# A change to a kernel

A Trainium2 kernel in raw Bass. Each change is traced through the code before it is run; then its result is given, and at the end why.

## The inputs

From the reference program:

~~~python
kernel_name = 'mk_gnn_resnorm_d4_gnn_r16_0a25a1'
~~~

The reference program's inputs, by name, type and shape:

~~~text
x: float32 [3125, 256]
src: int32 [53125]
dst: int32 [53125]
edge_type_3: int32 [53125]
edge_type_8: int32 [53125]
edge_weight: float32 [53125]
node_type_4: int32 [3125]
L0_gnn_W: float32 [256, 256]
L0_gnn_M: float32 [256, 256]
L1_gnn_W0: float32 [256, 256]
L1_gnn_al0: float32 [4, 64]
L1_gnn_ar0: float32 [4, 64]
L1_gnn_b0: float32 [256]
L1_gnn_W1: float32 [256, 256]
L1_gnn_al1: float32 [4, 64]
L1_gnn_ar1: float32 [4, 64]
L1_gnn_b1: float32 [256]
L2_gnn_W_Q: float32 [3, 4, 8, 32, 32]
L2_gnn_W_K: float32 [3, 4, 8, 32, 32]
L2_gnn_W_V: float32 [3, 4, 8, 32, 32]
L2_gnn_W_E: float32 [3, 3, 8, 32, 32]
L2_gnn_mu: float32 [3, 8, 3]
L2_gnn_Wo: float32 [3, 256, 256]
L2_gnn_bo: float32 [3, 256]
L2_gnn_ln1_g: float32 [3, 256]
L2_gnn_ln1_b: float32 [3, 256]
L2_gnn_ln2_g: float32 [3, 256]
L2_gnn_ln2_b: float32 [3, 256]
L2_gnn_w1: float32 [3, 256, 1024]
L2_gnn_b1: float32 [3, 1024]
L2_gnn_w2: float32 [3, 1024, 256]
L2_gnn_b2: float32 [3, 256]
L2_gnn_out_g: float32 [256]
L2_gnn_out_b: float32 [256]
L3_gnn_weight: float32 [8, 8192]
~~~

## The kernel

This version passes the check below. Parts that the changes do not touch are left out, as marked.

~~~python
from collections import namedtuple
from contextlib import ExitStack, contextmanager
import numpy as np
import concourse.bass as bass
from concourse import mybir
F32 = mybir.dt.float32
BF16 = mybir.dt.bfloat16
I32 = mybir.dt.int32
ALU = mybir.AluOpType
ACT = mybir.ActivationFunctionType
AX = mybir.AxisListType
P = 128
# ... lines 13 to 57 left out
    def wait(self, at=None):
# ... lines 59 to 74 left out
def build(nc, io):
# ... lines 76 to 155 left out
    with ExitStack() as sorting:
# ... lines 157 to 280 left out
        with stage() as s:
# ... lines 282 to 326 left out
            py = s.ps("py", [P, 512])
# ... lines 328 to 332 left out
            s_w, s_xt, s_xe, s_py, s_pw, s_ey, s_ew, s_ti, s_tz, s_tr, s_tt, s_ab = (
# ... lines 334 to 336 left out
            with nc.Block() as blk:
# ... lines 338 to 369 left out
                def _(e):
# ... lines 371 to 388 left out
                    def rows(u):
# ... lines 390 to 393 left out
                        last.then_inc(s_xt, 1)
# ... lines 395 to 431 left out
                def _(e):
# ... lines 433 to 455 left out
                    def columns(u):
                        e.wait_ge(s_xt, u + 1)
# ... lines 458 to 597 left out
    def order(text):
        return [(x[0], int(x[1:] or 0)) for x in text.split()]
# ... lines 600 to 603 left out
    def attend(Qs, heads, row, at_k, idx, table, scratch, lay, plus=None):
# ... lines 605 to 618 left out
        with stage() as s:
# ... lines 620 to 663 left out
            with nc.Block() as blk:
# ... lines 665 to 674 left out
                def _(e):
                    for w in range(nw):
                        for q in range(quads(w)):
                            if dots and w >= RW - 1:
                                e.wait_ge(s_pp, (w + 3 - RW) * NU + QU * (q + 1))
                            elif w >= RW:
# ... lines 681 to 691 left out
                def _(e):
# ... lines 693 to 742 left out
                    def agg(w, n):
# ... lines 744 to 749 left out
                        elif n % QU == 0:
# ... lines 751 to 760 left out
                    for r in range(nw + 2):
                        for kind, p in order_t:
                            if kind == "l" and r + 1 < nw:
                                tn = tiles(r + 1)
                            elif kind == "Q" and 0 < r < nw and p < quads(r):
                                qrows(r, tl, p)
                            elif kind == "h" and 0 < r < nw:
                                qhalf(r, tl, p)
                            elif kind == "n" and r + 1 < nw:
                                qhalf(r + 1, tn, p)
                            elif kind == "G" and r >= 2:
# ... lines 772 to 774 left out
                            elif kind == "C" and 0 < r <= nw:
# ... lines 776 to 837 left out
                def _(e):
                    C, M = Link(e, s_d), Link(e, s_ma)
# ... lines 840 to 842 left out
                    C.do(nc.vector.memset(inF[:, :, :], -BIG))
                    C.do(nc.vector.memset(inR[:, :, :], -BIG))
                    C.wait()
                    c_base, c_per, m_per = C.n, 11, 2
# ... lines 847 to 877 left out
                    def D1(w):
                        C.base, C.n = c_base + w * c_per, 0
                        e.wait_ge(s_T1, w + 1)
                        C.do(nc.vector.tensor_tensor_scan(F, pen[:, w, 0:P], sc_t, -BIG, ALU.add, ALU.max))
                        C.do(nc.vector.tensor_tensor_scan(R[:, ::-1], pen[:, w, 1:P + 1][:, ::-1], sc_t[:, ::-1], -BIG,
                                                          ALU.add, ALU.max))
                    def D2(w):
                        C.wait()
                        C.do(nc.vector.transpose(at_c(inF, 2), two(FR[:, P - 1:P + 31])))
                        C.do(nc.vector.transpose(at_c(inR, 2), two(FR[:, P:P + 32])))
                        C.wait(3)
                        C.do(nc.vector.tensor_tensor_scan(flat(outF[:, :, :]), link[:, w, :], flat(inF[:, :, :]), -BIG,
                                                          ALU.add, ALU.max))
                        C.wait(4)
                        C.do(nc.vector.tensor_tensor_scan(flat(outR[:, :, :])[:, ::-1], link[:, w, :][:, ::-1],
                                                          flat(inR[:, :, :])[:, ::-1], -BIG, ALU.add, ALU.max))
                        C.wait(5)
                        C.do(nc.vector.transpose(two(colF[:, :]), at_c(outF, 1)))
                        C.wait(6)
                        C.do(nc.vector.transpose(two(colR[:, :]), at_c(outR, 3)))
                        C.do(nc.vector.tensor_copy(inF[:, :, 0], outF[:, :, 2 * WC]))
                        C.wait(7)
                        C.do(nc.vector.tensor_tensor_scan(F, pen[:, w, 0:P], sc_t, colF[:, 0:1], ALU.add, ALU.max))
                        C.do(nc.vector.tensor_tensor(dg[:, :], outF[:, :, 1], outR[:, :, 2], ALU.subtract))
                    def D3(w):
                        C.wait(10)
                        nc.vector.tensor_tensor_scan(R[:, ::-1], pen[:, w, 1:P + 1][:, ::-1], F[:, ::-1], colR[:, 0:1],
                                                     ALU.add, ALU.max).then_inc(s_max, 1)
                        C.wait(11)
# ... lines 907 to 910 left out
                        assert C.n == c_per, C.n
# ... lines 912 to 936 left out
                    for r in range(nw + 2):
                        b = r - 2
                        for kind, p in order_v:
                            if kind == "s" and r < nw:
                                dot(r, p)
                            elif kind == "R" and r < nw:
                                red(r, p)
                            elif kind == "L" and r < nw:
                                leaky(r)
                            elif kind == "B" and r < T:
                                residual(r)
                            elif kind == "D" and 0 < r <= nw:
                                (D1, D2, D3)[p - 1](r - 1)
                            elif kind == "W" and b >= 0 and p < quads(b):
                                weigh(b, 4 * p, 4 * p + (2 if dots and p == NQ - 1 else 4)).then_inc(s_m, 1)
                            elif kind == "P" and b >= 1:
                                add(b - 1, tl, p)
                            elif kind == "t" and b >= 0:
                                tl = tiles(b)
                                rescale(b, tl)
                            elif kind == "A" and b >= 0 and p < count(b):
# ... lines 958 to 1234 left out
        ok = lambda t: 0 <= t < T
# ... lines 1236 to 1391 left out
    def dense_stage(l, nxt, Qs=None, idx8_i=None, w_s=None, lay=None, lo_s=None, tile_=None):
        front, end = l is not None, nxt is None
        split = not end
        with stage() as s:
            steps_ = range(-1 if front else -2, T + 11)
            ok = lambda t: 0 <= t < T
            tail = [s.ps(f"tail{k}", [P, 512]) for k in range(4)]
            s_v, s_xm, s_f, s_xt, s_gm, s_kv, s_q, s_h, s_z, s_q0 = (s.sem(n) for n in (
                "v", "xm", "f", "xt", "gm", "kv", "q", "h", "z", "q0"))
            s_sq = s.sem("sq")
            if front:
# ... lines 1403 to 1419 left out
                NG = 4 if end else 2
# ... lines 1421 to 1423 left out
                (s_wo, s_gb, s_w1, s_w2, s_n, s_ta, s_xa, s_b, s_hb, s_pb, s_va, s_rc, s_l1, s_r1, s_tc, s_xc, s_d, s_ge, s_e,
# ... lines 1425 to 1433 left out
            if not end:
                W = s.sb("W", [P, HALVES, NT, KW]) if split else s.sb("W", [P, HD, KW])
# ... lines 1436 to 1440 left out
                room = (X[:, :, :].rearrange("p t d -> p (t d)") if front else s.sb("room", [P, 26 * D])[:, :])
                if split:
# ... lines 1443 to 1454 left out
                if split:
                    po = tail
                    pt = (pac[:, D:2 * D] if front else s.ps("pt", [P, 512])[:, 0:D])
# ... lines 1458 to 1469 left out
            def kinds(u):
                k = [n for n, d in enumerate((1, 5, 6, 7) if end else (1, 5)) if ok(u - d)]
                return (k[0], k[-1] + 1) if k else (0, 0)
            if front:
# ... lines 1474 to 1479 left out
            with nc.Block() as blk:
                @blk.sync
                def _(e):
# ... lines 1483 to 1486 left out
                    if front:
# ... lines 1488 to 1501 left out
                        for k, name in ((6, "out_g"), (7, "out_b")):
                            if end:
                                e.dma_start(rows[:, k, :], io["L2_gnn_" + name].unsqueeze(0).to_broadcast([P, D])).then_inc(s_g2, 16)
                    if not end:
                        for t in range(NT) if not front else ():
                            e.dma_start(WK[t * HW:(t + 1) * HW, :, :],
                                        io["L2_gnn_W_K"][nxt, t, :, :, :].rearrange("h d x -> d h x")).then_inc(s_wp, 16)
                        for t in range(NE) if not front else ():
# ... lines 1510 to 1514 left out
                        for t in range(NT):
                            for name, a in (("W_Q", 0), ("W_V", HW)):
                                if split:
# ... lines 1518 to 1533 left out
                    if not front:
# ... lines 1535 to 1542 left out
                                    ).then_inc(s_mk[t % 4], 16)
                    if split:
                        for t in range(3):
                            types(t)
                        e.wait_ge(s_wt, 2)
                        for t in range(NT):
                            e.dma_start(fold_d[t, :, :, :].rearrange("h d y -> d h y"), fold[t * HW:(t + 1) * HW, :, :]).then_inc(s_fo, 16)
                        e.wait_ge(s_fo, 16 * NT)
                        for t in range(NT):
                            e.dma_start(W[:, :, t, 2 * HW:KW], fold_d[t, :, :, :].rearrange("(k c) d y -> (c d) k y", k=HALVES)
                                        ).then_inc(s_fi, 16)
                    for t in range(T):
                        if split and t + 3 < T:
                            types(t + 3)
                        if not front and t % 5 == 0:
                            e.wait_ge(s_h, t + 5)
                            e.dma_start(keep_x[:, t * D:(t + 5) * D], H[:, t:t + 5, :].rearrange("p t d -> p (t d)")).then_inc(s_kx, 16)
                        if not end:
                            o = tab_kv.rearrange("(s t p) c -> p s t c", s=NE, p=P)[:, :, t, :]
                            w = kv[:, t % 2, 1:, :, :].rearrange("p c h x -> p c (h x)")
                            e.wait_ge(s_kv, len(po) * (t + 1))
                            v = kv[:, t % 2, :, :, :].rearrange("p c h x -> p (c h x)")[:, D:D + W8]
                            e.dma_start(o[:, :, 0:W8], bc(v, 1, NE)).then_inc(s_o[t % 2], 16)
                            e.dma_start(o[:, :, W8:W8 + D], w[:, 1:, :]).then_inc(s_o[t % 2], 16)
                            if front and t % KT == KT - 1:
                                e.wait_ge(s_h, t + 1)
                                e.dma_start(keep_h[:, (t + 1 - KT) * D:(t + 1) * D],
                                            H[:, t + 1 - KT:t + 1, :].rearrange("p t d -> p (t d)")).then_inc(s_kh, 16)
                        else:
                            e.wait_ge(s_cd, 2 * t + 2)
                            e.wait_ge(s_ca, 2 * t + 2)
                            e.dma_start(tab_h.rearrange("(r t p) d -> p r t d", r=NR, p=P)[:, :, t, :], hs[:, t % NHS, :, :]
                                        ).then_inc(s_ho[t % NHS], 16)
                    if not end:
                        e.wait_ge(s_o[0], 32 * ((T + 1) // 2))
                        e.wait_ge(s_o[1], 32 * (T // 2))
                        if not front:
                            e.wait_ge(s_kx, 16 * (T // 5))
                            e.wait_ge(s_kt, 64)
                        else:
                            e.wait_ge(s_kh, 16 * (T // KT))
                    else:
                        e.wait_ge(s_kt, 32)
                        for k in range(NHS):
                            e.wait_ge(s_ho[k], 16 * (T // NHS))
                @blk.gpsimd
                def _(e):
                    for u in steps_:
                        if front and ok(u + 1):
                            t = u + 1
                            if t == 0:
                                e.wait_ge(s_bo, 16)
                            if t % KT == 0:
                                e.wait_ge(s_hl[t // KT], 16)
                            nc.gpsimd.tensor_tensor(H[:, t, :], H[:, t, :], bo, ALU.add).then_inc(s_hb, 1)
                        t = u - 2
                        if not end and ok(t):
                            e.wait_ge(s_xa if front else s_y, t + 1)
                            nc.gpsimd.memset(acc[:, t, :], 0.0)
                        t = u - 8
                        if end and ok(t):
                            e.wait_ge(s_x, t + 1)
                            nc.gpsimd.tensor_copy(acc[:, t, 0:D], X[:, t, :])
                        t = u - 1
                        if front and ok(t):
                            e.wait_ge(s_l1, t + 1)
                            if t == 0:
                                e.wait_ge(s_gb, 48)
                            if t >= 4:
                                e.wait_ge(s_pe, t - 3)
                            nc.gpsimd.tensor_tensor(R1[:, t % 4, :], H[:, t, :], b2, ALU.add).then_inc(s_r1, 1)
                        t = u - 5
                        if not end and not split and ok(t):
                            e.wait_ge(s_h, t + 1)
                            if t >= 2:
                                e.wait_ge(s_f, 2 * t - 2)
                            nc.gpsimd.tensor_tensor(
                                xm[:, t % 2, :, :, :], bc(H[:, t, :].rearrange("p (h x) -> p h x", h=HD), 2, NT),
                                bc(bc(masks[:, t, :], 1, HD), 3, HW), ALU.mult).then_inc(s_xm, 1)
                @blk.tensor
# ... lines 1623 to 1629 stand in the diff
                        for h in HALFS:
                            last = nc.tensor.transpose(pac[:, h * P:(h + 1) * P], acc[:, t, h * P:(h + 1) * P], ident[:, :])
                        last.then_inc(s_ta, 1)
                    def B(t):
                        if t == 0:
                            e.wait_ge(s_wo, 16)
                        e.wait_ge(s_xa, t + 1)
                        if ok(t - 4):
                            e.wait_ge(s_pe, t - 3)
                        elif t >= 1:
                            e.wait_ge(s_pb, t)
                        for h in HALFS:
                            last = nc.tensor.matmul(pbe[:, 0:D], xa[:, t % 2, h * P:(h + 1) * P], Wo[:, h, :],
                                                    start=(h == 0), stop=(h == 1))
                        last.then_inc(s_b, 1)
                    def C(t):
# ... lines 1646 to 1655 stand in the diff
                            last = nc.tensor.transpose(pac[:, h * P:(h + 1) * P], H[:, t, h * P:(h + 1) * P], ident[:, :])
                        last.then_inc(s_tc, 1)
                    def D_(t, g):
                        if t == 0 and g == 0:
                            e.wait_ge(s_w1, 32)
                        e.wait_ge(s_xc, t + 1)
                        if t >= 1:
                            e.wait_ge(s_ge, 2 * t - 1 + g)
                        for f in range(4):
                            for h in HALFS:
                                fb = 4 * g + f
                                last = nc.tensor.matmul(ph[g][:, f * P:(f + 1) * P], w1[:, h, fb * P:(fb + 1) * P],
                                                        xc[:, t % 2, h * P:(h + 1) * P], start=(h == 0), stop=(h == 1))
                        last.then_inc(s_d, 1)
                    def E_(t):
                        if t == 0:
                            e.wait_ge(s_w2, 16)
                        e.wait_ge(s_ge, 2 * t + 2)
                        if ok(t + 3):
                            e.wait_ge(s_pb, t + 4)
                        else:
                            e.wait_ge(s_pe, t)
                        for f in range(FB):
                            last = nc.tensor.matmul(pbe[:, 0:D], hT[:, t % 2, f, :], w2[:, f, :],
                                                    start=(f == 0), stop=(f == FB - 1))
                        last.then_inc(s_e, 1)
                    def F_(t, k):
                        e.wait_ge(s_xm, t + 1)
                        if 2 * t + k >= 1:
                            e.wait_ge(s_xt, 2 * t + k)
                        for j in range(4):
                            last = nc.tensor.transpose(pt[:, j * P:(j + 1) * P],
                                                       xm[:, t % 2, 4 * k + j, :, :].rearrange("p m x -> p (m x)"), ident[:, :])
# ... lines 1689 to 1698 stand in the diff
                            last = nc.tensor.transpose(pt[:, k * P:(k + 1) * P], H[:, t, k * P:(k + 1) * P], ident[:, :])
                        last.then_inc(s_f, 1)
                    def GS(t):
                        if t == 0:
                            e.wait_ge(s_wq, 16 * 2 * NT)
                            e.wait_ge(s_fi, 16 * NT)
                        e.wait_ge(s_xm, t + 1)
                        if t >= 1:
                            e.wait_ge(s_kv, RG4 * t)
                        for k in HALFS:
                            for m in range(NT):
                                for c in range(RG4):
                                    g = slice(c * HW, (c + 1) * HW)
                                    last = nc.tensor.matmul(po[c][:, k * KW:(k + 1) * KW], xm[g, t % 2, m, k, :], W[g, k, m, :],
                                                            start=(m == 0), stop=(m == NT - 1))
                                    if k and m == NT - 1:
                                        last.then_inc(s_gm, 1)
                    def G(t):
                        if t == 0:
                            e.wait_ge(s_wq, 16 * 2 * NT)
                            e.wait_ge(s_wt, 2)
                        e.wait_ge(s_xt, 2 * t + 2)
                        for k, hd in enumerate(HBANKS):
                            if t >= 1:
                                e.wait_ge(s_kv, 3 * t - 2 + k)
                            for j, h in enumerate(hd):
                                last = nc.tensor.matmul(po[k][:, j * KW:(j + 1) * KW], xT[:, t % 2, h, :], W[:, h, :],
                                                        start=True, stop=True)
                            last.then_inc(s_gm, 1)
                    def FX(t):
                        e.wait_ge(s_x, t + 1)
                        if ok(t + 8):
                            e.wait_ge(s_xa, t + 9)
                        elif ok(t + 5):
                            e.wait_ge(s_xc, t + 6)
                        else:
                            e.wait_ge(s_xx, t)
                        for h in HALFS:
                            last = nc.tensor.transpose(pac[:, D + h * P:D + (h + 1) * P], X[:, t, h * P:(h + 1) * P], ident[:, :])
                        last.then_inc(s_fx, 1)
                    def GX(t):
                        if t == 0:
                            e.wait_ge(s_w3, 128)
                        e.wait_ge(s_xx, t + 1)
                        if t >= 1:
                            e.wait_ge(s_cd, 2 * t)
                            e.wait_ge(s_ca, 2 * t)
                        for h in HALFS:
                            for c in range(4):
                                g = slice(c * HW, (c + 1) * HW)
                                last = nc.tensor.matmul(p3[c][:, h * D:(h + 1) * D], xx[g, t % 2, h * P:(h + 1) * P],
                                                        W3[g, h, :, :].rearrange("p r x -> p (r x)"), start=True, stop=True)
                                if h:
                                    last.then_inc(s_g3, 1)
                    for u in steps_:
                        if not end and u == 3:
                            e.wait_ge(s_wp, 16 * (NT + NE))
                            for h in range(HD):
                                last = nc.tensor.transpose(tail[h // 4][0:HW, (h % 4) * P:(h % 4 + 1) * P], WK[:, h, :], ident[:, :])
                                if h % 4 == 3:
                                    last.then_inc(s_t, 1)
                        if not end and u == 4:
                            e.wait_ge(s_e2, 2)
                            for h in range(HD):
                                last = nc.tensor.matmul(tail[2 + h // 4][:, (h % 4) * P:(h % 4) * P + NE * HW], WKT[:, h, :],
                                                        WE[:, :, h, :], start=True, stop=True)
                                if h % 4 == 3:
                                    last.then_inc(s_m2, 1)
                        if front:
                            if ok(u):
                                A(u)
                            if ok(u - 3):
# ... lines 1771 to 1789 stand in the diff
                            GS(u - 7)
                        elif not end and ok(u - 7):
                            G(u - 7)
                        if front and ok(u - 4):
                            E_(u - 4)
                def relations(t, c):
                    return hs[:, t % NHS, :, :].rearrange("p r (h b x) -> p h b r x", h=2, b=4)[:, :, c, :, :]
                def heads_of(k):
                    return po[k][:, 0:len(HBANKS[k]) * KW].rearrange("p (h c) -> p h c", c=KW)
                @blk.scalar
                def _(e):
                    if front and not end:
                        for t in range(NT):
                            e.dma_start(WK[t * HW:(t + 1) * HW, :, :],
                                        io["L2_gnn_W_K"][nxt, t, :, :, :].rearrange("h d x -> d h x")).then_inc(s_wp, 16)
                        for t in range(NE):
                            e.dma_start(WE[:, t, :, :], io["L2_gnn_W_E"][nxt, t, :, :, :].rearrange("h d x -> d h x")
                                        ).then_inc(s_wp, 16)
                    def EA(t):
                        e.wait_ge(s_ta, t + 1)
                        if t >= 2:
                            e.wait_ge(s_b, t - 1)
                        nc.scalar.copy(xa[:, t % 2, :], pac[:, 0:D]).then_inc(s_xa, 1)
                    def SQ(u):
                        k0, k1 = kinds(u)
                        if k1 > k0:
                            e.wait_ge(s_va, n_va[u])
                            if u - 2 in n_sq and n_sq[u - 2]:
                                e.wait_ge(s_rc, n_sq[u - 2])
                            nc.scalar.activation(rs[:, u % 2, k0:k1], mva[:, u % 2, k0:k1, 1], ACT.Sqrt, bias=eps_c[:, :]
                                                 ).then_inc(s_sq, 1)
                    def GE(t, g):
                        e.wait_ge(s_d, 2 * t + g + 1)
                        if t >= 2:
                            e.wait_ge(s_e, t - 1)
                        for f in range(4):
                            last = nc.scalar.activation(hT[:, t % 2, 4 * g + f, :], ph[g][:, f * P:(f + 1) * P], ACT.Gelu,
                                                        bias=b1[:, 4 * g + f:4 * g + f + 1])
                        last.then_inc(s_ge, 1)
                    def EC(t):
                        e.wait_ge(s_tc, t + 1)
                        if t >= 2:
                            e.wait_ge(s_d, 2 * t - 2)
                        nc.scalar.copy(xc[:, t % 2, :], pac[:, 0:D]).then_inc(s_xc, 1)
                    def EF(t, k):
                        e.wait_ge(s_f, 2 * t + k + 1)
                        if t >= 2:
                            e.wait_ge(s_gm, 3 * t - 3)
                        nc.scalar.copy(xT[:, t % 2, 4 * k:4 * k + 4, :].rearrange("p h n -> p (h n)"), pt[:, :]).then_inc(s_xt, 1)
                    def ES(t):
                        e.wait_ge(s_f, t + 1)
                        if t >= 2:
                            e.wait_ge(s_xm, t - 1)
                        nc.scalar.copy(xs[:, t % 2, :, :].rearrange("p k n -> p (k n)"), pt).then_inc(s_xt, 1)
                    def KV(t):
                        if t >= 2:
                            e.wait_ge(s_o[t % 2], 32 * (t // 2))
                            e.wait_ge(s_q, t - 1)
                        for c in range(RG4) if split else ():
                            e.wait_ge(s_gm, RG4 * t + c + 1)
                            nc.scalar.copy(kv[:, t % 2, :, :, :].rearrange("p w (k c) x -> p c k w x", k=HALVES)[:, c, :, :, :],
                                           po[c][:, 0:HALVES * KW].rearrange("p (k w x) -> p k w x", k=HALVES, x=HW)).then_inc(s_kv, 1)
                        for k, hd in enumerate(HBANKS) if not split else ():
                            e.wait_ge(s_gm, 3 * t + k + 1)
                            nc.scalar.copy(kv[:, t % 2, :, hd[0]:hd[-1] + 1, :].rearrange("p c h x -> p h c x"),
                                           heads_of(k).rearrange("p h (c x) -> p h c x", x=HW)).then_inc(s_kv, 1)
                        e.wait_ge(s_kv, len(po) * (t + 1))
                        nc.scalar.copy(Qs[:, t, 0, :], kv[:, t % 2, 0, :, :].rearrange("p h x -> p (h x)")).then_inc(s_q0, 1)
                    def EX(t):
                        e.wait_ge(s_fx, t + 1)
                        if t >= 2:
                            e.wait_ge(s_g3, 4 * t - 4)
                        nc.scalar.copy(xx[:, t % 2, :], pac[:, D:2 * D]).then_inc(s_xx, 1)
                    def H3(t, c):
                        e.wait_ge(s_g3, 4 * t + c + 1)
                        if t >= NHS:
                            e.wait_ge(s_ho[t % NHS], 16 * (t // NHS))
                        nc.scalar.copy(relations(t, c), p3[c][:, :].rearrange("p (h r x) -> p h r x", h=2, r=NR)).then_inc(s_ca, 1)
                    for u in steps_:
                        t = u + 1
                        if not front and ok(t):
                            e.wait_ge(s_y, t + 1)
                            nc.scalar.activation(Z[:, t % 3, :], Y[:, t % 3, :], ACT.Relu, scale=-1.0).then_inc(s_z0, 1)
                            e.wait_ge(s_z0, t + 1)
                            nc.scalar.activation(Z[:, t % 3, :], Z[:, t % 3, :], ACT.Exp, scale=-1.0).then_inc(s_ez, 1)
                        if not front and ok(u) and u % 5 == 4:
                            e.wait_ge(s_va, u + 1)
                            nc.scalar.activation(rs0[:, u - 4:u + 1], mv[:, u - 4:u + 1, 1], ACT.Sqrt, bias=eps_c[:, :]
                                                 ).then_inc(s_sq, 1)
                        if not end and u == 3:
                            for k in range(2):
                                e.wait_ge(s_t, k + 1)
                                nc.scalar.copy(WKT[:, 4 * k:4 * k + 4, :].rearrange("p j x -> p (j x)"), tail[k][0:HW, :]
                                               ).then_inc(s_e2, 1)
                        if front:
                            if ok(u):
                                EA(u)
                            if ok(u - 3):
# ... lines 1888 to 1897 stand in the diff
                        if end and ok(u - 9):
                            H3(u - 9, 1)
# ... lines 1900 to 1907 stand in the diff
                            KV(u - 7)
                        if end and ok(u - 9):
                            H3(u - 9, 3)
                @blk.vector
                def _(e):
                    L = Link(e, s_v)
                    def N(t):
                        nc.vector.tensor_tensor(acc[:, t, 0:D].rearrange("p (h x) -> p h x", h=HD),
                                                acc[:, t, 0:D].rearrange("p (h x) -> p h x", h=HD),
                                                bc(r[:, t, :], 2, HW), ALU.mult).then_inc(s_n, 1)
                    def MK(t):
                        e.wait_ge(s_xt, t + 1)
                        e.wait_ge(s_mk[t % 4], 16 * (t // 4 + 1))
                        if t >= 2:
                            e.wait_ge(s_gm, RG4 * (t - 1))
                        nc.vector.tensor_tensor(xm[:, t % 2, :, :, :], bc(xs[:, t % 2, :, :], 1, NT), bc(mk[:, t % 4, :, :], 2, HALVES),
                                                ALU.mult).then_inc(s_xm, 1)
                    def QR(t):
                        e.wait_ge(s_q0, t + 1)
                        q0 = kv[:, t % 2, 0, :, :].rearrange("p h x -> p (h x)")
                        nc.vector.tensor_tensor(q1[:, :], q0, Qs[:, t, 0, :], ALU.subtract).then_inc(s_q, 1)
                        e.wait_ge(s_q, t + 1)
                        L.step(nc.vector.tensor_copy(Qs[:, t, 1, :], q1[:, :]))
                        L.step(nc.vector.tensor_tensor(Qs[:, t, 2, :], q1[:, :], Qs[:, t, 1, :], ALU.subtract))
                    def H3(t, c):
                        e.wait_ge(s_g3, 4 * t + c + 1)
                        if t >= NHS:
                            e.wait_ge(s_ho[t % NHS], 16 * (t // NHS))
                        nc.vector.tensor_copy(relations(t, c), p3[c][:, :].rearrange("p (h r x) -> p h r x", h=2, r=NR)
                                              ).then_inc(s_cd, 1)
                    if front:
                        L.step(nc.vector.tensor_scalar(r[:, :, :], acc[:, 0:T, D:W8], 1e-10, None, ALU.add))
                        L.step(nc.vector.reciprocal(r[:, :, :], r[:, :, :]))
                    else:
                        L.step(nc.vector.tensor_scalar(r[:, :, :], acc[:, 0:T, D:W8], 0.5, None, ALU.max))
                        L.step(nc.vector.reciprocal(r[:, :, :], r[:, :, :]))
                    for u in steps_:
                        if not end and u == 4:
                            e.wait_ge(s_mu, 16)
                            L.step(nc.vector.tensor_scalar(mus[:, :, :], mus[:, :, :], float(HW) ** -0.5, None, ALU.mult))
                        if not end and u == 5:
                            for k in range(2):
                                e.wait_ge(s_m2, k + 1)
                                folded = fold[:, 4 * k:4 * k + 4, :] if split else W[:, 4 * k:4 * k + 4, 2 * HW:KW]
                                nc.vector.tensor_tensor(
                                    folded.rearrange("p h (t x) -> p h t x", t=NE),
                                    tail[2 + k][:, :].rearrange("p (h y) -> p h y", h=4)[:, :, 0:NE * HW].rearrange(
                                        "p h (t x) -> p h t x", t=NE),
                                    bc(mus[:, 4 * k:4 * k + 4, :], 3, HW), ALU.mult).then_inc(s_wt, 1)
                        if front:
                            tb, te, t3, t4, par = u - 1, u - 5, u - 6, u - 7, u % 2
                            k0, k1 = kinds(u)
                            if ok(te):
                                e.wait_ge(s_e, te + 1)
                                e.wait_ge(s_r1, te + 1)
                                nc.vector.tensor_tensor(H[:, te, :], pbe[:, 0:D], R1[:, te % 4, :], ALU.add).then_inc(s_pe, 1)
                            if ok(tb):
                                e.wait_ge(s_b, tb + 1)
                                e.wait_ge(s_hb, tb + 1)
                                nc.vector.tensor_tensor(H[:, tb, :], pbe[:, 0:D], H[:, tb, :], ALU.add).then_inc(s_pb, 1)
                            if end and ok(t3):
                                L.do(nc.vector.bn_stats(st[:, 2, :], H[:, t3, :]))
                            if end and ok(t4):
                                L.do(nc.vector.bn_stats(st[:, 3, :], X[:, t4, :]))
                            if ok(u + 1):
                                N(u + 1)
                            if ok(te):
                                e.wait_ge(s_pe, te + 1)
                                L.do(nc.vector.bn_stats(st[:, 1, :], H[:, te, :]))
                            if ok(tb):
                                e.wait_ge(s_pb, tb + 1)
                                L.do(nc.vector.bn_stats(st[:, 0, :], H[:, tb, :]))
                            if k1 > k0:
                                L.wait()
                                for k in reversed(range(k0, k1)):
                                    nc.vector.bn_aggr(mva[:, par, k, :], st[:, k, :]).then_inc(s_va, 1)
                        if not front:
                            t = u + 1
                            if ok(t):
                                for h in range(4):
# ... lines 1988 to 2006 left out
                        if not end and ok(u - 8):
                            QR(u - 8)
                        if end and ok(u - 9):
                            H3(u - 9, 0)
                        if front and k1 > k0:
# ... lines 2012 to 2029 left out
                            if end and ok(t3):
                                first_half(t3, 2, og)
                            if end and ok(t4):
# ... lines 2033 to 2039 left out
                            if end and ok(t3):
# ... lines 2041 to 2046 left out
                            if end and ok(te):
                                e.wait_ge(s_h, te + 1)
                        if end and ok(u - 9):
                            H3(u - 9, 2)
                        if split and ok(u - 6):
# ... lines 2052 to 2160 left out
~~~

## The check

Each version is built for the chip and then run in the instruction-level simulator with its race detector on. The run must end, and the outputs must be finite and agree with the reference within bounds. A version can fail by a data race, a semaphore race, a deadlock, NaN or inf, wrong values, a read of memory that it has not written, or a refusal by the build. The simulator fills memory that was never written with NaN and refuses most reads of bytes that still belong to an earlier tile.

## Change 1, to the kernel above

~~~diff
--- before.py
+++ after.py
@@ -1623,7 +1623,9 @@
                 def _(e):
                     def A(t):
                         e.wait_ge(s_n, t + 1)
-                        if ok(t - 3):
+                        if split and ok(t - 7):
+                            e.wait_ge(s_xt, t - 6)
+                        elif ok(t - 3):
                             e.wait_ge(s_xc, t - 2)
                         elif t >= 1:
                             e.wait_ge(s_xa, t)
@@ -1646,10 +1648,10 @@
                         e.wait_ge(s_l1, t + 1)
                         if end and ok(t - 6):
                             e.wait_ge(s_xx, t - 5)
-                        elif split and ok(t - 4):
-                            e.wait_ge(s_xt, t - 3)
                         elif ok(t + 2):
                             e.wait_ge(s_xa, t + 3)
+                        elif split:
+                            e.wait_ge(s_xt, t - 4)
                         else:
                             e.wait_ge(s_xc, t)
                         for h in HALFS:
@@ -1689,10 +1691,8 @@
                         last.then_inc(s_f, 1)
                     def FS(t):
                         e.wait_ge(s_h, t + 1)
-                        if front and ok(t + 6):
-                            e.wait_ge(s_xa, t + 7)
-                        elif front and ok(t + 3):
-                            e.wait_ge(s_xc, t + 4)
+                        if front and ok(t + 4):
+                            e.wait_ge(s_xc, t + 5)
                         elif t >= 1:
                             e.wait_ge(s_xt, t)
                         for k in HALFS:
@@ -1771,19 +1771,21 @@
                                 D_(u - 3, 0)
                             if end and ok(u - 8):
                                 FX(u - 8)
+                            if split and ok(u - 2):
+                                C(u - 2)
                             if ok(u - 1):
                                 B(u - 1)
-                        if split and ok(u - 6):
-                            FS(u - 6)
-                        elif not end and ok(u - 6):
+                        if not end and not split and ok(u - 6):
                             F_(u - 6, 0)
                         if end and ok(u - 9):
                             GX(u - 9)
                         if front:
                             if ok(u - 3):
                                 D_(u - 3, 1)
-                            if ok(u - 2):
+                            if not split and ok(u - 2):
                                 C(u - 2)
+                        if split and ok(u - 6):
+                            FS(u - 6)
                         if not end and not split and ok(u - 6):
                             F_(u - 6, 1)
                         if split and ok(u - 7):
@@ -1888,10 +1890,10 @@
                                 if u == 3:
                                     e.wait_ge(s_w1, 32)
                                 GE(u - 3, 0)
+                            if split and ok(u - 2):
+                                EC(u - 2)
                             SQ(u)
-                        if split and ok(u - 6):
-                            ES(u - 6)
-                        elif not end and ok(u - 6):
+                        if not end and not split and ok(u - 6):
                             EF(u - 6, 0)
                         if end and ok(u - 8):
                             EX(u - 8)
@@ -1900,8 +1902,10 @@
                         if front:
                             if ok(u - 3):
                                 GE(u - 3, 1)
-                            if ok(u - 2):
+                            if not split and ok(u - 2):
                                 EC(u - 2)
+                        if split and ok(u - 6):
+                            ES(u - 6)
                         if not end and not split and ok(u - 6):
                             EF(u - 6, 1)
                         if not end and ok(u - 7):
~~~

### Trace

1. The diff, hunk by hunk.
 - `A(t)`: for `split` and `ok(t - 7)` it waits `s_xt >= t - 6` in place of `s_xc`; PSUM `pac[:, 0:D]`.
 - `C(t)`: the `split` branch with `s_xt, t - 3` goes; `ok(t + 2)` is tried first, then `split` waits `s_xt >= t - 4`; `pac[:, 0:D]`.
 - `FS(t)`: for `front` it waits `s_xc >= t + 5` if `ok(t + 4)`, else `s_xt >= t`; `pt`, which is `pac[:, D:2 * D]` when `front`.
 - Tensor loop: for `split`, `C(u - 2)` moves ahead of `B(u - 1)`, and `FS(u - 6)` moves after `D_(u - 3, 1)`.
 - Scalar loop: for `split`, `EC(u - 2)` moves ahead of `SQ(u)`, and `ES(u - 6)` moves after `GE(u - 3, 1)`.

2. Which stages change? `split = not end`. With `end`, `A` takes its old `ok(t - 3)` line, `C` keeps `s_xx`, then `s_xa`, then `s_xc`, and both loops keep their order. With `front` false, `A`, `B`, `C` do not run; `FS` keeps `s_xt >= t` and writes its own `pt`, while the tensor order stays FS, GS and the scalar order ES, KV. Only `front and split` really changes.

3. The bank there: `pac` has A, C and FS as writers and EA, EC, ES as readers. The Trainium skill (PSUM) says a TensorE write and a ScalarE read of one bank and quadrant at once are an error even at disjoint columns, so each writer must wait for the reader of the immediately preceding writer. New tensor order in step u: A(u), D_(u-3,0), C(u-2), B(u-1), D_(u-3,1), FS(u-6), GS(u-7), E_(u-4).

4. Does A wait for the right reader? The writer before A(t) is FS(t-7) of step t-1 if it exists. Its reader ES(t-7) brings `s_xt` to t-6.
 - t=0: no wait and no earlier user. t=1, 2: EA(t-1) through `s_xa >= t`.
 - t=3..6: C(t-3) of step t-1, wait `s_xc >= t - 2`, EC(t-3). No FS exists yet.
 - t=7: FS(0), wait `s_xt >= 1`. t=10: FS(3), wait 4. t=T-1: FS(T-8), wait T-7.
 Every case names the exact reader.

5. Does C? C(t) runs at u=t+2, after A(t+2). For t <= T-3 it waits `s_xa >= t + 3`, the increment of EA(t+2). Dropping the old `s_xt` wait leaves ES(t-5) as a possible gap, but A(t+2) itself waited `s_xt >= t - 4`, which is ES(t-5). For t=T-2 and T-1 there is no A; the preceding writer is FS(t-5), and `s_xt >= t - 4` is again ES(t-5). This closes the drain.

6. Does FS? FS(t) runs at u=t+6 after C(t+4): `s_xc >= t + 5` is EC(t+4). FS(0) waits 5, FS(T-5) waits T. For t=T-4 onward no C remains, the preceding writer is FS(t-1), and `s_xt >= t` is ES(t-1). EC(T-1) was already waited for by FS(T-5).

7. Overwriting a column range is also covered: A(t) over C(t-3)'s columns needs EC(t-3) done; FS(t-7), earlier on the queue, waited `s_xc >= t - 2`. C(T-2) over A(T-1)'s columns needs EA(T-1); C(T-3) waited `s_xa >= T`. Nothing is left open in the bank.

8. Can C ahead of B deadlock? C(u-2) waits `s_l1 >= u - 1`, row u-2. Vector step u starts on `s_b`, with B(u-1) now behind C, so row u-2's `s_l1` must come from vector step u-1 or earlier. The normalising lines are left out. The printed evidence: `kinds` has delay 1 for row u-1, `SQ(u)` takes `mva[:, u % 2]` in the same step, and the block `if front and k1 > k0` follows under the same step's guard. GpSimd also waits for `s_l1` of row u-1 in its step u. So row u-2 belongs to vector step u-1, which needs B(u-2), SQ(u-1) and older work. No cycle shows.

9. Can EC ahead of SQ deadlock? EC(u-2) needs C(u-2), which needs A(u) and D_(u-3,0). A(u) needs `s_n` for row u from vector step u-1 and ES(u-7) from scalar step u-1. D_(u-3,0) needs EC(u-3) and GE(u-4,0), both from scalar step u-1. GE(u-3,0) ahead of EC needs D_(u-3,0), ahead of C. SQ(u) needs B(u-1), after C; B needs EA(u-1) and `s_pe` of row u-5, which vector step u makes at its start from E_(u-5). All point backwards.

10. Does late ES starve anyone? ES(u-6) needs FS(u-6), which needs row u-6 of `s_h`; the printed `s_h, te + 1` wait in the end case puts that row in vector step u-1. MK(u-6) is at the end of vector step u and needs ES(u-6), after GE(u-3,1), which needs D_(u-3,1), ahead of FS. GS(u-7) needs MK(u-7), a step earlier, and KV(u-8). E_(u-4) needs `s_pb` u, from the start of vector step u after B. KV(u-7) follows GS(u-7). No loop.

11. SBUF reuse: EC(t) writes `xc[:, t % 2]` after `s_d >= 2 * t - 2`, that is D_(t-2,1), issued in the preceding step. ES writes `xs` after `s_xm >= t - 1`. Both guards travel with the moved functions.

12. Semaphores: in this stage `s_xt` rises only in ES, `s_xc` only in EC, `s_xa` only in EA, each on one strictly ordered queue, and all waits are monotone. No operand, shape or allocation changes, and transposes into `pac` accumulate nothing.

13. Weighing: the riskiest new access is C(t) writing `pac` without its own `s_xt` wait, closed by A's `s_xt >= t - 6` just ahead on the queue, and in the drain by `s_xt >= t - 4`. One residue is the left-out `s_l1` lines, where the printed lines agree with an earlier-step producer. The forecast is that the version passes.

Verdict before the run: it passes the check (chance of passing: 91 in 100).

### Result

The version passed the check. It also gave the right result on a Trainium2 chip.

## Why change 1 passed

A near version failed with a data race:

~~~text
PsumBankConflict: PSUM bank conflict (core 0): PE WRITE(pac_63037) and the earlier Activation READ(pac_63037) both use PSUM bank 4, partitions 0-31, and nothing orders them: the earlier instruction is Activation instruction #4585 and engine PE is only synchronized with Activation instructions through #4580.
Prior Instruction I-66177 : ACT TensorCopy wait:S[xm_63014]>=17 out=[dt.float32@xs_63075_set:[[512, 128], [1, 256]]] in=[dt.float32@pac_63037_set+256:[[512, 128], [1, 256]]]  update:S[xt_63016]++1
[cut]
~~~

From that version to this one:

~~~diff
--- before.py
+++ after.py
@@ -1651,4 +1651,6 @@
                         elif ok(t + 2):
                             e.wait_ge(s_xa, t + 3)
+                        elif split:
+                            e.wait_ge(s_xt, t - 4)
                         else:
                             e.wait_ge(s_xc, t)
~~~

The tightest place is the drain of the `front and split` stage, where `A`, `C` and `FS` share the bank of `pac`. The Trainium skill (PSUM) states the deciding rule: a TensorE write and a ScalarE read of one bank and quadrant must not overlap, even at different columns. Each writer must therefore wait for the previous writer's reader.

`C(t)` runs in step t + 2. While `ok(t + 2)` holds, `A(t + 2)` ahead of it in that step has, from t = 5 on, waited `s_xt >= t - 4`; for smaller t no `FS` has run yet. For the last two rows there is no such `A`; the previous writer is `FS(t - 5)`, and `e.wait_ge(s_xt, t - 4)` names its reader `ES(t - 5)`.

The near version lacked only that branch, so those rows waited `s_xc >= t`, meaning `EC(t - 1)`. On the scalar queue `EC(t - 1)` stands ahead of `ES(t - 5)`, so the later read stayed open.

The message shows this: the prior read has `xs_63075_set` as output, starts at `pac` + 256 and waits `xm` >= 17. `ES(t)` waits `s_xm >= t - 1`, so it is `ES(18)`. The write is likely `C(23)`, since 23 - 5 = 18; the message does not print the row.

The trace in hindsight. Step 5 decided it: in the drain, `s_xt >= t - 4` is `ES(t-5)`. The near version's message fits that pair.



Steps 8 and 10 rested partly on left-out lines: where `s_l1` and `s_h` rise, and the body that calls `MK`. The pass settles for the simulator that no deadlock follows from running `C` ahead of `B` or `EC` ahead of `SQ`. The chip's right result is a separate run.

To carry over. When transposes sharing a PSUM bank are reordered on the tensor queue, find for each writer the reader of the write just before it, and repeat this for the last rows, where a stage that carried the wait no longer runs.
